# A change to a kernel

A Trainium2 kernel in raw Bass. Each change is traced through the code before it is run; then its result is given, and at the end why.

## The inputs

From the reference program:

~~~python
kernel_name = 'mk_flamingo_gated_d1_seqx_r4_4e4fe0'
~~~

The reference program's inputs, by name, type and shape:

~~~text
x: float32 [2, 1024, 256]
ctx_768: float32 [2, 64, 192]
g_xattn: float32 [1]
g_ffn: float32 [1]
L0_xattn_g_x: float32 [256]
L0_xattn_b_x: float32 [256]
L0_xattn_g_c: float32 [192]
L0_xattn_b_c: float32 [192]
L0_xattn_Wq: float32 [256, 1024]
L0_xattn_Wk: float32 [192, 1024]
L0_xattn_Wv: float32 [192, 1024]
L0_xattn_Wo: float32 [1024, 256]
L0_ffn_router_w: float32 [256, 8]
L0_ffn_router_b: float32 [8]
L0_ffn_w1: float32 [8, 256, 512]
L0_ffn_b1: float32 [8, 512]
L0_ffn_w2: float32 [8, 512, 256]
L0_ffn_b2: float32 [8, 256]
L0_ffn_sw1: float32 [2, 256, 512]
L0_ffn_sb1: float32 [2, 512]
L0_ffn_sw2: float32 [2, 512, 256]
L0_ffn_sb2: float32 [2, 256]
~~~

## The kernel

This version passes the check below. Parts that the changes do not touch are left out, as marked.

~~~python
import numpy as np
import concourse.bass as bass
from concourse import mybir
from contextlib import ExitStack
F32 = mybir.dt.float32
F32R = mybir.dt.float32r
I32 = mybir.dt.int32
U32 = mybir.dt.uint32
ALU = mybir.AluOpType
ACT = mybir.ActivationFunctionType
AX = mybir.AxisListType
P = 128
BATCH, SEQ, D = 2, 1024, 256
TOK = BATCH * SEQ
NT = TOK // P
TPB = SEQ // P
KD = D // P
H, DH, CTX, CDIM = 16, 64, 64, 192
NPAIR = H // 2
HJ = H * CTX
KC, CK = 2, CDIM // 2
E, S, HID = 8, 2, 512
HC = HID // P
SHC = S * HC
TOPK = 2
# ... lines 26 to 31 left out
SUB = 256
TPS = SUB // P
NSUB = TOK // SUB
EARLY = 6
PAIRS = SHC // 2
BANK = 512
INNER = H * DH
EPS = 1e-5
SCALE = 1.0 / np.sqrt(DH)
BIAS_ROWS = E + S
GROUPS = ((0, 4), (4, 8), (8, NT))
RANK_TILES = NT // 2
RANKED = (slice(0, RANK_TILES), slice(RANK_TILES, NT))
LEAD = 4
GROUP_OUT = 4
NAME_TILES = (E - 1) * NT + SLOT_TILES
NAME = 3
IN_FLIGHT = 4
# ... lines 50 to 55 stand in the diff
    st = ExitStack()
    with st:
        def sb(name, shape, dt=F32):
            return st.enter_context(nc.sbuf_tensor(name, shape, dt))
        def sem(name):
            return st.enter_context(nc.semaphore(name))
        psum = st.enter_context(nc.psum_tensor("psum", [P, 8 * BANK], F32))
        bank = [psum[:, i * BANK:(i + 1) * BANK] for i in range(8)]
# ... lines 64 to 67 left out
        HT_WORDS, W_WORDS, SW_WORDS = SHC * SUB, E * HC * D, S * KD * HID
        AT_X = 0
        AT_COLS = AT_X + NT * D
        AT_Y = AT_COLS + 2 * KD * SUB
        AT_YT = AT_Y + 2 * KC * INNER
        AT_W = AT_YT + KD * TOK
        AT_SW = AT_W + 2 * W_WORDS
        AT_STEP = AT_SW + 4 * SW_WORDS
# ... lines 76 to 82 left out
        def at_words(name, shape, word, dt=F32):
            return nc.alloc_sbuf_tensor_at(name, shape, dt, offset=origin + 4 * word)
# ... lines 85 to 90 left out
        A_WORDS = BATCH * KD * HJ
        A = split("A", [P, BATCH, KD, HJ], AT_W, AT_W + A_WORDS)
        VW = split("VW", [P, BATCH, NPAIR, D], AT_W + 2 * A_WORDS, AT_W + 3 * A_WORDS)
# ... lines 94 to 102 left out
        wk_sb = at_words("wk_sb", [P, KC, INNER], AT_Y)
        wv_sb = at_words("wv_sb", [P, KC, INNER], AT_Y + KC * INNER)
# ... lines 105 to 110 stand in the diff
                got.append(at_words(name, shape, word, dt))
                word += int(np.prod(shape[1:]))
                word = -(-word // 8) * 8
            return got, word
        (ctx_sb, cn, cnT, kbd, wqT), end = row_of(AT_W + 2 * A_WORDS, [
# ... lines 116 to 126 stand in the diff
        (vec_rows, cvec_rows, b2_rows, st1, ones, before, iota_e_i, iota_tile_i, iota_slot_i,
         iota_e, iota_tile, iota_slot, oh, chosen, run_a0, run_a1, run_b0, run_b1, run_e0, run_e1, full_tile, tiles_e,  tot, place, picked, pos_f, passed,
         emap_f, first_row, unused, two_u, ends_s, moved, moved_f, val, idx, prob, dif, ex, den, mv1, ve1, ra, rq, rb, r1, mx, sm, rinv, lg, v8, i8), end = row_of(scratch, [
# ... lines 130 to 140 left out
             ("tot", [P, NT, E], F32), ("place", [P, NT, E], F32), ("picked", [P, TOPK, NT, E], F32),
             ("pos_f", [P, TOPK, NT], F32), ("passed", [P, SLOT_TILES, E - 1], F32), ("emap_f", [P, SLOT_TILES], F32), ("first_row", [P, E], F32), ("unused", [P, 2, E], F32), ("two_u", [P, E], F32), ("ends_s", [P, E], F32),
             ("moved", [P, SLOT_TILES, E - 1], F32), ("moved_f", [P, SLOT_TILES], F32),
             ("val", [P, NT, TOPK], F32), ("idx", [P, NT, TOPK], F32), ("prob", [P, TOPK, NT], F32),
# ... lines 145 to 151 stand in the diff
        def shared_buffers(name, cols_at, stage_at):
            return (split(name + "_cols", [P, TPS, KD, P], cols_at, cols_at + KD * SUB),
                    at_words(name + "_stage", [P, 2, 2, SUB], stage_at),
                    split(name + "_hT", [P, SHC, SUB], stage_at + 4 * SUB, stage_at + 4 * SUB + HT_WORDS))
        early = shared_buffers("early", AT_COLS, AT_STEP)
        SUB_WORDS = 2 * KD * SUB + 4 * SUB + 2 * HT_WORDS
        late = shared_buffers("late", AT_W + W_WORDS, AT_W + W_WORDS + 2 * KD * SUB)
# ... lines 159 to 178 left out
        ident = sb("ident", [P, P])
        vec_col, cvec_col = sb("vec_col", [P, NVEC]), sb("cvec_col", [CK, NCVEC])
        sb1_col = vec_col[:, 0:SHC]
        gx_col, bx_col = (vec_col[:, SHC + i * KD:SHC + (i + 1) * KD] for i in range(2))
# ... lines 183 to 189 stand in the diff
        tg = sb("tg", [P, 2])
        half_tg = sb("half_tg", [P, 1])
        minus_half = sb("minus_half", [P, NT])
        eps_col, warm = sb("eps_col", [P, 1]), sb("warm", [P, 1])
# ... lines 194 to 205 left out
        ld_ctx, ld_cvec, ld_v, ld_o, ld_small, ld_gate, ld_b2, rows_moved = (
            sem(n) for n in ("ld_ctx", "ld_cvec", "ld_v", "ld_o", "ld_small", "ld_gate", "ld_b2", "rows_moved"))
        NK = 2
        ld_k = [sem(f"ld_k{i}") for i in range(NK)]
        NX, NQ = 4, 2
        ld_q = [sem(f"ld_q{i}") for i in range(NQ)]
        ld_x = [sem(f"ld_x{i}") for i in range(NX)]
        ld_sw, ld_w1, ld_w2 = (sem(n) for n in ("ld_sw", "ld_w1", "ld_w2"))
        consts, consts_a, counters, zeros_ready, names_filled, rows_zeroed, b2_hi, b2_ready = (
            sem(n) for n in ("consts", "consts_a", "counters", "zeros_ready", "names_filled", "rows_zeroed", "b2_hi",
                             "b2_ready"))
        cmv_ready, cve_ready, crc_ready, cn_ready, cnt_psum, cnt_ready = (
            sem(n) for n in ("cmv_ready", "cve_ready", "crc_ready", "cn_ready", "cnt_psum", "cnt_ready"))
        kv_zeroed, cvec_psum, cvec_ready, vec_psum, vec_ready, kv_psum, kv_ready, wqt_psum, wqt_ready = (
            sem(n) for n in ("kv_zeroed", "cvec_psum", "cvec_ready", "vec_psum", "vec_ready", "kv_psum", "kv_ready",
                             "wqt_psum", "wqt_ready"))
        wqt_act = sem("wqt_act")
        fold_psum, fold_hi, fold_lo, vw_psum, vw_hi, vw_lo = (
            sem(n) for n in ("fold_psum", "fold_hi", "fold_lo", "vw_psum", "vw_hi", "vw_lo"))
        st1_ready, mv1_ready, r1_step, r1_ready, tg_ready, htg_ready = (
            sem(n) for n in ("st1_ready", "mv1_ready", "r1_step", "r1_ready", "tg_ready", "htg_ready"))
        z_ready, zt_psum, xn_raw_ready, xn_hi_ready, xn_ready, s_psum, max_ready, sub_ready, exp_ready = (
            sem(n) for n in ("z_ready", "zt_psum", "xn_raw_ready", "xn_hi_ready", "xn_ready", "s_psum", "max_ready",
                             "sub_ready", "exp_ready"))
        half_ready, sum_ready, rcp_ready, p_ready, pt_psum, pt_hi_ready, pt_lo_ready, o_psum = (
            sem(n) for n in ("half_ready", "sum_ready", "rcp_ready", "p_ready", "pt_psum", "pt_hi_ready", "pt_lo_ready",
                             "o_psum"))
# ... lines 233 to 240 stand in the diff
        route, chosen_ready, count_psum, dif_ready, ex_ready, pos_ready, routed_all = (
            sem(n) for n in ("route", "chosen_ready", "count_psum", "dif_ready", "ex_ready", "pos_ready", "routed_all"))
        first_pair_used = sem("first_pair_used")
        cols_hi, cols_ready, comb_step, cur_ready, sh_psum, sh_raw, sh_hi, sh_lo, acc_psum, acc_free = (
            sem(n) for n in ("cols_hi", "cols_ready", "comb_step", "cur_ready", "sh_psum", "sh_raw",
                             "sh_hi", "sh_lo", "acc_psum", "acc_free"))
        names_ready, weights_kept, scattered = sem("names_ready"), sem("weights_kept"), sem("scattered")
        pair_summed, summed = sem("pair_summed"), sem("summed")
        table_loaded = [sem(f"table_loaded{i}") for i in range(IN_FLIGHT)]
        got = [sem(f"got{i}") for i in range(NT // GROUP_OUT)]
        xsl_loaded = [sem(f"xsl_loaded{i}") for i in range(2)]
        xsl2_loaded = [sem(f"xsl2_loaded{i}") for i in range(2)]
        half_used, sw_moved = (sem(n) for n in ("half_used", "sw_moved"))
        w1_moved = sem("w1_moved")
        xt_psum, xt_hi, xt_lo, b1_ready, h_psum, h_ready, ht_psum, ht_raw, ht_hi, ht_lo, ye_psum, ye_ready = (
            sem(n) for n in ("xt_psum", "xt_hi", "xt_lo", "b1_ready", "h_psum", "h_ready", "ht_psum", "ht_raw", "ht_hi",
                             "ht_lo", "ye_psum", "ye_ready"))
        y_stored = [sem(f"y_stored{i}") for i in range(2)]
        bias_psum = sem("bias_psum")
        out_ready, out_stored = sem("out_ready"), sem("out_stored")
# ... lines 261 to 266 left out
        def at(t):
            return bass.ds(t, 1)
        def peeled(t):
            return isinstance(t, int)
        STEPS = range(-LEAD, NT + 3)
        LOOP0, LOOP1 = LEAD, NT - LEAD
        ROWS_FIRST = (NT - 2, NT - 1, NT)
        TOGETHER = 4
        WQ_BANK, K_BANKS, VEC_BANK = 1, (5, 6), 7
# ... lines 276 to 284 left out
        def attention(eng, step, before={}):
            for i in range(STEPS.start, LOOP0):
                if i in before:
                    before[i]()
# ... lines 289 to 299 stand in the diff
        W1_HI = {1: (0, 1, 2), 2: (3, 4, 5), 3: (6, 7)}
        W2_HI = {3: (1,), 4: (2, 3, 4, 5), 5: (6, 7)}
# ... lines 302 to 324 left out
        def routed(eng, step, double, before={}):
# ... lines 326 to 339 left out
        ACC, LAST_ACC = 6, 2
# ... lines 341 to 347 left out
        def _(sp):
            sp.dma_start(ctx_sb[:, :], ctx.rearrange("b j c -> (b j) c")).then_inc(ld_ctx, 16)
            sp.dma_start(cvec_rows[KC:2 * KC, :], b_c.rearrange("(k p) -> k p", p=CK)).then_inc(ld_cvec, 16)
# ... lines 351 to 363 left out
                         sw1.rearrange("s (k p) n -> p s k n", p=P)).then_inc(ld_sw, 16)
            sp.dma_start(sw_raw[:, SW_WORDS:].rearrange("p (m n) -> p m n", m=SHC),
# ... lines 366 to 374 stand in the diff
            sp.wait_ge(zeros_ready, 3)
            sp.dma_start(names.rearrange("(p j) c -> p j c", p=P), no_names[:, :, :]).then_inc(names_filled, 16)
            def move_rows():
                sp.wait_ge(b2_ready, 1)
                sp.wait_ge(counters, 6)
                for b in range(BLOCKS):
                    for n in range(COPIES):
                        first = b * GAP + n * BIAS_ROWS
                        sp.dma_start(bias_rows[first:first + BIAS_ROWS, :].bitcast(F32),
                                     b2_split[n * GAP:n * GAP + BIAS_ROWS, :].bitcast(F32)).then_inc(rows_moved, 16)
            def keep_y(t):
                sp.wait_ge(y_ready, t + 1)
                sp.dma_start(y_row_tiles[t], ybuf[:, t % 2, :]).then_inc(y_kept[t % 2], 16)
# ... lines 388 to 398 left out
            sp.wait_ge(pos_ready, TOPK * len(RANKED))
            sp.wait_ge(names_filled, 16)
            sp.dma_start(w2_raw[:, :, :, :], w2.rearrange("e (m p) n -> p e m n", p=P)).then_inc(ld_w2, 16)
            sp.wait_ge(scattered, 16 * TOPK * NT)
# ... lines 403 to 438 left out
        def _(pool):
# ... lines 440 to 467 left out
            def twice_first(n_group):
                first, end = GROUPS[n_group]
                g, n = slice(first, end), n_group * 6
                pool.wait_ge(mv1_ready, end)
                nc.gpsimd.tensor_scalar(ve1[:, g], mv1[:, g, 1], EPS, None, ALU.add).then_inc(r1_step, 1)
# ... lines 473 to 476 left out
            def twice_last(n_group):
                first, end = GROUPS[n_group]
# ... lines 479 to 482 left out
                nc.gpsimd.tensor_scalar(rq[:, g], rq[:, g], EPS, None, ALU.add).then_inc(r1_step, 1)
# ... lines 484 to 490 left out
            def beside_last():
# ... lines 492 to 498 stand in the diff
                        pool.wait_ge(mv2_ready, i)
                        nc.gpsimd.tensor_tensor(ve2[:, q:q + 1], mv2[:, q, 1:2], eps_col[:, :], ALU.add).then_inc(ve2_ready, 1)
# ... lines 501 to 564 left out
            def gather(s):
# ... lines 566 to 578 left out
                into, loaded = (xsl3, xsl2_loaded) if d == 0 else (xsl2, xsl2_loaded) if wide(d) else (xsl, xsl_loaded)
# ... lines 580 to 623 left out
        def _(act):
# ... lines 625 to 638 left out
            def blocks(dst, n, src, scale):
                act.wait_ge(kv_psum, n + 1)
                g = n % 2
                src = src[:, :].rearrange("p (c b j) -> p c b j", c=NPAIR // 2, b=BATCH)
                for a in range(2):
                    rows = slice(a * DH, (a + 1) * DH)
                    nc.scalar.activation(dst[rows, g * 4:(g + 1) * 4, :, a * CTX:(a + 1) * CTX], src[rows],
                                         ACT.Copy, scale=float(scale)).then_inc(kv_ready, 1)
# ... lines 647 to 655 left out
            nc.scalar.activation(vec_col[:, :], bank[VEC_BANK][:, 0:NVEC], ACT.Copy).then_inc(vec_ready, 1)
# ... lines 657 to 668 left out
            def values_out(pieces):
                for n in pieces:
                    b, c = VW_ORDER[n]
                    act.wait_ge(vw_psum, n + 1)
                    nc.scalar.activation(VW[0][:, b, c:c + 2, :],
                                         bank[VW_BANKS[n]].rearrange("p (c n) -> p c n", c=2),
                                         ACT.Copy).then_inc(vw_hi, 1)
# ... lines 676 to 682 stand in the diff
                        act.wait_ge(sub_ready, i + 2)
                        nc.scalar.activation(Eb[q][:, :, :], Eb[q][:, :, :], ACT.Exp).then_inc(exp_ready, 1)
# ... lines 685 to 701 left out
                if has(i + 3):
# ... lines 703 to 705 left out
                    for k in range(KD):
                        last = nc.scalar.activation(xn_raw[:, q, k, :], bank[0][:, k * P:(k + 1) * P], ACT.Identity,
                                                    bias=bx_col[:, k:k + 1], scale=gx_col[:, k:k + 1])
# ... lines 709 to 728 stand in the diff
                    act.wait_ge(ld_sw, 32)
                    piece = bass.ds((i - LOOP0) * SW_PIECE, SW_PIECE)
                    nc.scalar.activation(sw_s[0][:, piece], sw_raw[:, piece], ACT.Copy).then_inc(sw_hi_ready, 1)
# ... lines 732 to 734 left out
            def w1_copy(e):
                if e == 0:
                    act.wait_ge(ld_w1, 16)
                nc.scalar.activation(w1_s[0][:, e, :, :], w1_raw[:, e, :, :], ACT.Copy).then_inc(w1_hi_ready, 1)
            W2_FREE = {1: 0, 2: 0, 3: 0, 4: 0, 5: 2, 6: 4, 7: 6, 0: 6}
            def w2_copy(e):
# ... lines 741 to 744 left out
                nc.scalar.activation(w2_s[0][:, e, :, :], w2_raw[:, e, :, :], ACT.Copy).then_inc(w2_hi_ready, 1)
            def activations(j, buffers):
                _, stage, _ = buffers
# ... lines 748 to 751 left out
            def activations_kept(c, j, buffers):
                _, stage, (hT_h, _) = buffers
                act.wait_ge(sh_raw, c * PAIRS + (j + 1))
                nc.scalar.activation(hT_h[:, 2 * j:2 * j + 2, :], stage[:, j % 2, :, :], ACT.Copy).then_inc(sh_hi, 1)
            def shared(c, buffers, pairs=range(PAIRS), copies=(), ahead=None):
                for j in pairs:
                    act.wait_ge(sh_psum, c * PAIRS + (j + 1))
                    if j == PAIRS - 1 and ahead and c > 1:
                        ahead()
                    if not (peeled(c) and (c in (0, LAST) and j < 2)):
                        act.wait_ge(sh_lo, c * PAIRS + (j - 1))
                    activations(j, buffers)
                    activations_kept(c, j, buffers)
                    if j == PAIRS - 1 and ahead and c == 1:
                        ahead()
                    if c == 1:
                        due = copies if j == PAIRS - 1 else ()
                    else:
                        due = copies[2:] if j == PAIRS - 1 else copies[j:j + 1] if j < 2 else ()
                    for copy in due:
                        copy()
# ... lines 773 to 787 left out
            def first_columns():
                act.wait_ge(yt_ready, TPS)
                act.wait_ge(names_filled, 16)
                columns(0, early)
# ... lines 792 to 798 stand in the diff
            warm_gelu()
            def copies(c):
                return ([lambda e=e: w1_copy(e) for e in W1_HI.get(c, ())]
                        + [lambda e=e: w2_copy(e) for e in W2_HI.get(c, ())])
# ... lines 803 to 809 left out
            def output(s, par):
                act.wait_ge(ye_psum, s + 1)
                if not peeled(s) or s >= 2:
                    act.wait_ge(y_stored[par], tiles_before(s, par))
                nc.scalar.activation(ysl[:, par, :], bank[6 + par][:, 0:D], ACT.Identity,
                                     scale=table[:, at(s), 2:3].rearrange("p a c -> p (a c)")).then_inc(ye_ready, 1)
# ... lines 816 to 819 left out
            def step(s, par):
                if s + 1 == DOUBLE0:
                    turned_wide(s + 1, 0)
                elif s + 1 < SLOT_TILES:
                    if s != SINGLE1:
                        turned(s + 1, 1 - par)
                else:
                    act.wait_ge(h_psum, SLOT_TILES)
                    columns(EARLY, late)
                if s == SINGLE1 + 1:
                    output(s - 3, 0)
                    output(s - 2, 1)
                elif s >= 2 and s != SINGLE1:
                    output(s - 2, par)
                act.wait_ge(ht_psum, s + 1 if s < DOUBLE0 else s + 1 - 2 * DOUBLES)
                act.wait_ge(b1_ready, s + 1)
                if s >= 1:
                    act.wait_ge(ht_lo, s)
                for m in range(HC):
                    last = nc.scalar.activation(hr[:, m, :], bank[4 + par][:, m * P:(m + 1) * P], ACT.Gelu,
                                                bias=b1_cur[:, par, m:m + 1])
                last.then_inc(ht_raw, 1)
                act.wait_ge(ht_raw, s + 1)
                if s == SINGLE1:
                    act.wait_ge(half_used, 2 * DOUBLES)
                nc.scalar.activation(hr_hi[:, par, :, :], hr[:, :, :], ACT.Copy).then_inc(ht_hi, 1)
            def double(d, par, s, j):
# ... lines 847 to 853 left out
                def kept(h):
# ... lines 855 to 885 left out
        def _(pe):
# ... lines 887 to 922 left out
            nc.tensor.transpose(bank[VEC_BANK][:, 0:NVEC], vec_rows[:, :], ident[0:NVEC, 0:NVEC]).then_inc(vec_psum, 1)
# ... lines 924 to 945 left out
            def values():
                pe.wait_ge(ld_o, 16)
                for n, (b, c0) in enumerate(VW_ORDER):
                    if n == 0:
                        pe.wait_ge(kv_ready, 6)
                    if VW_BANKS[n] == 0:
                        pe.wait_ge(xn_raw_ready, 2)
# ... lines 953 to 956 left out
                    for u in range(2):
                        last = nc.tensor.matmul(bank[VW_BANKS[n]][:, u * D:(u + 1) * D],
                                                vbd[:, c0 + u, b, :], wo_sb[:, c0 + u, :], start=True, stop=True)
# ... lines 960 to 966 stand in the diff
                        for c in range(NPAIR):
# ... lines 968 to 971 left out
                            if c == NPAIR // 2 and (fixed is None or i >= 2):
                                pe.wait_ge(yt_ready, i - 1)
                            last = nc.tensor.transpose(bank[6 + c // 4][:, (c % 4) * P:(c % 4 + 1) * P],
                                                       Eb[par][:, 2 * c:2 * c + 2, :].rearrange("p h j -> p (h j)"), ident[:, :])
                            if c % 4 == 3:
                                last.then_inc(pt_psum, 1)
# ... lines 978 to 985 stand in the diff
                            last = nc.tensor.transpose(bank[0][:, k * P:(k + 1) * P], zbuf[:, q, k * P:(k + 1) * P], ident[:, :])
                        last.then_inc(zt_psum, 1)
                def scores_ahead(halves=range(2)):
                    if has(i + 2):
# ... lines 990 to 1021 left out
                if fixed == NT - 2:
                    first_counts()
# ... lines 1024 to 1041 stand in the diff
                    for p_part, v_part in parts:
                        for c in range(NPAIR):
                            last = nc.tensor.matmul(bank[1][:, 0:D], p_part[:, c, :],
                                                    v_part[:, at(b), c, :].rearrange("p b n -> p (b n)"),
                                                    start=start and n == 0, stop=stop and n == NPAIR - 1)
                            n += 1
                    return last
                if has(i):
# ... lines 1050 to 1056 stand in the diff
                if fixed == NT:
                    hidden_first(4)
                    project_first(0, range(1))
                if has(i - 1):
                    pe.wait_ge(y_ready, i)
                    for k in range(KD):
                        last = nc.tensor.transpose(bank[7][:, k * P:(k + 1) * P], ybuf[:, q, k * P:(k + 1) * P], ident[:, :])
# ... lines 1064 to 1072 stand in the diff
                for j, us in parts or [(j, range(2)) for j in pairs]:
                    if (not peeled(c) or c >= 1) and 0 in us:
                        pe.wait_ge(sh_raw, (c - 1) * PAIRS + (j + 1))
# ... lines 1076 to 1092 left out
            def projection(buffers, acc):
# ... lines 1094 to 1105 left out
                def add_bias(turn, slot):
                    pe.wait_ge(cur_ready, turn_of(turn) + 1)
# ... lines 1108 to 1111 left out
            def project(c, buffers, with_bias=True, with_later=False, acc=ACC, bias=None, ahead=None):
                products, hT_h, hT_l, add_bias = projection(buffers, acc)
                turn, slot = bias or (c, 0)
                if acc == ACC:
                    pe.wait_ge(acc_free, c * TPS + TPS)
                for j in range(PAIRS):
                    if j == PAIRS - 1 and ahead:
                        ahead()
                    pe.wait_ge(sh_hi, c * PAIRS + (j + 1))
# ... lines 1121 to 1125 left out
                    if j >= 1:
                        pe.wait_ge(sh_lo, c * PAIRS + j)
                        products(j - 1, hT_l, sw2_s[0:1])
                pe.wait_ge(sh_lo, c * PAIRS + PAIRS)
# ... lines 1130 to 1151 left out
            def project_first_rest(j, tiles):
                pe.wait_ge(sh_lo, j + 1)
                products(j, hT_l, sw2_s[0:1], tiles=tiles)
            products, hT_h, hT_l, _ = projection(early, ACC)
# ... lines 1156 to 1161 stand in the diff
            for j in range(2, PAIRS):
                pe.wait_ge(sh_lo, j + 1)
                products(j, hT_l, sw2_s[0:1], stop=(j == PAIRS - 1))
# ... lines 1165 to 1175 left out
            def turn(s, par):
# ... lines 1177 to 1244 left out
            def step(s, par):
                pe.wait_ge(xt_lo, s + 1)
                if s < DOUBLE0:
                    if s >= 2:
                        pe.wait_ge(h_ready, s - 1)
                elif s < SINGLE1 + 2:
                    pe.wait_ge(ht_raw, s - 3)
                else:
                    pe.wait_ge(h_ready, s - 1 - 2 * DOUBLES)
                n, e = 0, expert(s)
                for x_part, w_part in ((xsT_hi, w1_s[0]), (xsT_hi, w1_s[1]), (xsT_lo, w1_s[0])):
                    for k in range(KD):
                        last = nc.tensor.matmul(bank[2 + par][:, :], x_part[:, k, :],
                                                w_part[:, at(e), k, :].rearrange("p e n -> p (e n)"),
                                                start=(n == 0), stop=(n == 3 * KD - 1))
                        n += 1
                last.then_inc(h_psum, 1)
                if s + 1 < SLOT_TILES:
                    fetch(s + 1, entry(s + 1))
                    if s + 1 == DOUBLE0:
                        turn_wide(xsl3, xsl2_loaded, 16, s + 1, 0)
                    else:
                        turn(s + 1, 1 - par)
                if s == SINGLE1 + 1:
                    give_wide(s - 3, 1)
                elif s >= 2 and s != SINGLE1:
                    if s == 2:
                        pe.wait_ge(w2_ready, E)
                        pe.wait_ge(acc_free, EARLY * TPS + 2)
                    give(s - 2, par, s - 2)
                if s < 2:
                    left_of_last_early(s)
                pe.wait_ge(h_ready, s + 1 if s < DOUBLE0 else s + 1 - 2 * DOUBLES)
                if s >= 2:
                    pe.wait_ge(ht_raw, s - 1)
                for m in range(HC):
                    last = nc.tensor.transpose(bank[4 + par][:, m * P:(m + 1) * P], hs[:, m * P:(m + 1) * P], ident[:, :])
                last.then_inc(ht_psum, 1)
# ... lines 1283 to 1320 left out
            pe.wait_ge(sh_raw, EARLY * PAIRS)
# ... lines 1322 to 1329 left out
            project(EARLY, late)
            pe.wait_ge(sh_raw, LAST * PAIRS + TPS)
            project(LAST, final, acc=LAST_ACC, bias=(EARLY, 1))
        @block.vector
# ... lines 1334 to 1339 stand in the diff
            nc.vector.bn_aggr(mvc[:, :], stc[:, :]).then_inc(cmv_ready, 1)
            dve.wait_ge(crc_ready, 1)
# ... lines 1342 to 1344 left out
            def rank_tables():
# ... lines 1346 to 1348 left out
                dve.wait_ge(cnt_psum, KC)
                nc.vector.tensor_scalar(cnT[0:CK, 1, :], bank[CN_BANKS[1]][0:CK, 0:P], gc_col[:, 1:2], bc_col[:, 1:2],
                                        ALU.mult, ALU.add).then_inc(cnt_ready, 1)
# ... lines 1352 to 1370 left out
            for n in WQ_DVE:
                dve.wait_ge(wqt_psum, n + 1)
                src = bank[WQ_BANK + n].rearrange("p (c k n) -> p c k n", c=2, k=KD)
                nc.vector.tensor_copy(wqT[:, n * 2:(n + 1) * 2, :, :], src).then_inc(wqt_ready, 1)
# ... lines 1375 to 1388 left out
            def values_rest(pieces):
                for n in pieces:
# ... lines 1391 to 1393 left out
                    nc.vector.tensor_tensor(VW[1][:, b, c:c + 2, :], bank[VW_BANKS[n]].rearrange("p (c n) -> p c n", c=2),
                                            VW[0][:, b, c:c + 2, :].bitcast(F32), ALU.subtract).then_inc(vw_lo, 1)
            def small_things():
                dve.wait_ge(ld_b2, (2 + 2 * COPIES) * 16)
                nc.vector.tensor_copy(b2_split[:, :], b2_rows[:, :]).then_inc(b2_hi, 1)
                dve.wait_ge(b2_hi, 1)
                r = slice(2 * GAP, 3 * GAP)
                nc.vector.tensor_tensor(b2_split[r, :], b2_rows[r, :], b2_split[r, :].bitcast(F32), ALU.subtract
                                        ).then_inc(b2_ready, 1)
# ... lines 1403 to 1409 stand in the diff
                    if has(i - 1):
                        dve.wait_ge(r2_ready, i)
                        if fixed is None or i >= 3:
                            dve.wait_ge(yt_psum, i - 2)
                            dve.wait_ge(y_kept[q], tiles_before(i - 1, q))
                        row = xs_all[:, at(i - 1), :].rearrange("p a d -> p (a d)")
                        nc.vector.tensor_scalar(ybuf[:, q, :], row, mv2[:, q, 0:1], r2[:, q:q + 1], ALU.subtract, ALU.mult
                                                ).then_inc(y_ready, 1)
                def maximum():
                    if has(i + 2):
# ... lines 1420 to 1433 stand in the diff
                    if fixed == LOOP0 - 1:
                        dve.wait_ge(r1_ready, len(GROUPS))
                    if fixed is None or i >= -2:
# ... lines 1437 to 1451 left out
                if has(i):
                    dve.wait_ge(pt_psum, i * 2 + 2)
                    dve.wait_ge(pt_hi_ready, i + 1)
                    nc.vector.tensor_tensor(pt_lo[:, :, :], psum[:, 6 * BANK:8 * BANK].rearrange("p (c n) -> p c n", c=NPAIR),
                                            pt_hi[:, :, :].bitcast(F32), ALU.subtract).then_inc(pt_lo_ready, 1)
# ... lines 1457 to 1464 left out
                if has(i + 1):
                    alone()
                    dve.wait_ge(half_ready, i + 2)
                    nc.vector.tensor_reduce(sm[:, q, :], half_sum[:, :, :], AX.X, ALU.add).then_inc(sum_ready, 1)
                    dve.wait_ge(sum_ready, i + 2)
                    nc.vector.reciprocal(rinv[:, q, :], sm[:, q, :]).then_inc(rcp_ready, 1)
# ... lines 1471 to 1473 left out
                if not turn and fixed not in ROWS_FIRST:
# ... lines 1475 to 1498 stand in the diff
            def link(ins):
# ... lines 1500 to 1507 left out
            def hidden_rest(c, j, buffers):
                _, stage, (hT_h, hT_l) = buffers
                dve.wait_ge(sh_hi, c * PAIRS + (j + 1))
# ... lines 1511 to 1513 left out
            def choose(n):
# ... lines 1515 to 1521 stand in the diff
                                                 idx[:, g, k].unsqueeze(2).broadcast_to([P, RANK_TILES, E]), ALU.is_equal))
                nc.vector.tensor_tensor(chosen[:, g, :], oh[:, 0, g, :], oh[:, 1, g, :], ALU.add).then_inc(chosen_ready, 1)
            def weigh(n):
# ... lines 1525 to 1529 left out
                if n == 0:
                    dve.wait_ge(names_ready, 2 * TOPK)
# ... lines 1532 to 1569 left out
            def bias_weights(c, *later):
                tiles = [comb[:, bass.ds(b * TPS, TPS), :] for b in (c, *later)]
# ... lines 1572 to 1596 left out
            def add_later(c):
                dve.wait_ge(bias_psum, c - DELAY + 1)
                for t in range(TPS):
                    row = xs_all[:, at((c - DELAY) * TPS + t), :].rearrange("p a d -> p (a d)")
                    nc.vector.scalar_tensor_tensor(row, bank[1][:, t * D:(t + 1) * D], half_tg[:, 0:1], row, ALU.mult,
# ... lines 1602 to 1607 stand in the diff
            dve.wait_ge(htg_ready, 1)
            for t in range(TPS):
# ... lines 1610 to 1717 left out
            def step(s, par):
                if s != SINGLE1:
                    bias_and_hidden(s, par)
                if s + 1 < SLOT_TILES:
                    fetch(s + 1, entry(s + 1))
                    if s + 1 == DOUBLE0:
                        turned_wide(s + 1, 0)
                    else:
                        turned(s + 1, 1 - par)
                if s >= 1 and s != SINGLE1:
                    hidden_left(s - 1, 1 - par)
                if s == DOUBLE0 - 3:
                    dve.wait_ge(sw_moved, 16)
                    dve.wait_ge(ht_psum, 1)
                    dve.wait_ge(w1_ready, E)
                    fetch(2, entry(tile_of(0)))
                    move_weights(0, 0)
                    move_weights(0, 1)
                if s == DOUBLE0 - 2:
                    fetch(3, entry(tile_of(1)))
                    move_weights(1, 0)
                if s == DOUBLE0 - 1:
                    move_weights(1, 1)
                if s + 1 == SLOT_TILES:
                    columns_rest(EARLY, late)
# ... lines 1743 to 1819 left out
~~~

## The check

Each version is built for the chip and then run in the instruction-level simulator with its race detector on. The run must end, and the outputs must be finite and agree with the reference within bounds. A version can fail by a data race, a semaphore race, a deadlock, NaN or inf, wrong values, a read of memory that it has not written, or a refusal by the build. The simulator fills memory that was never written with NaN and refuses most reads of bytes that still belong to an earlier tile.

## Change 1, to the kernel above

~~~diff
--- before.py
+++ after.py
@@ -50,6 +50,7 @@
 BACK = 4
 COPIES = 3
 GAP = 32
+GATED = P // GAP
 BLOCKS = P // GAP
 def build(nc, x, ctx, g_xattn, g_ffn, g_x, b_x, g_c, b_c, Wq, Wk, Wv, Wo,
           router_w, router_b, w1, b1, w2, b2, sw1, sb1, sw2, sb2, out):
@@ -105,6 +106,9 @@
         wq_sb = at_words("wq_sb", [P, KD, INNER], AT_YT)
         wo_sb = at_words("wo_sb", [P, NPAIR, D], AT_YT + KD * INNER)
         b2_split = at_words("b2_split", [COPIES * GAP, D], AT_Y, F32R)
+        yTb = at_words("yTb", [P, GATED, KD, P], AT_Y + D)
+        gate_cols = at_words("gate_cols", [P, P], AT_Y + D + GATED * KD * P)
+        assert D + (GATED * KD + 1) * P <= KC * INNER
         def row_of(word, specs):
             got = []
             for name, shape, dt in specs:
@@ -116,11 +120,11 @@
             ("ctx_sb", [P, CDIM], F32), ("cn", [P, CDIM], F32), ("cnT", [P, KC, P], F32),
             ("kbd", [P, NPAIR, BATCH, P], F32), ("wqT", [P, NPAIR, KD, P], F32)])
         assert end <= AT_W + 4 * A_WORDS
-        (Eb0, Eb1, half_sum, zbuf, xn_raw, xn_hi, xn_lo, pt_hi, pt_lo, ybuf, yTb, vbd), scratch = row_of(AT_STEP, [
+        (Eb0, Eb1, half_sum, zbuf, xn_raw, xn_hi, xn_lo, pt_hi, pt_lo, ybuf, vbd), scratch = row_of(AT_STEP, [
             ("Eb0", [P, H, CTX], F32), ("Eb1", [P, H, CTX], F32), ("half_sum", [P, H, CTX // 2], F32),
             ("zbuf", [P, 2, D], F32), ("xn_raw", [P, 2, KD, P], F32), ("xn_hi", [P, 2, KD, P], F32R),
             ("xn_lo", [P, 2, KD, P], F32R), ("pt_hi", [P, NPAIR, P], F32R), ("pt_lo", [P, NPAIR, P], F32R),
-            ("ybuf", [P, 2, D], F32), ("yTb", [P, 2, KD, P], F32), ("vbd", [P, NPAIR, BATCH, P], F32)])
+            ("ybuf", [P, 2, D], F32), ("vbd", [P, NPAIR, BATCH, P], F32)])
         Eb = (Eb0, Eb1)
         NVEC, NCVEC = SHC + 2 * KD + E * HC, 2 * KC
         PADT, PADE = RANK_TILES // 2, E // 2
@@ -145,7 +149,7 @@
              ("dif", [P, NT], F32), ("ex", [P, NT], F32), ("den", [P, NT], F32),
              ("mv1", [P, NT, 2], F32), ("ve1", [P, NT], F32), ("ra", [P, NT], F32), ("rq", [P, NT], F32),
              ("rb", [P, NT], F32), ("r1", [P, NT], F32), ("mx", [P, 2, H], F32), ("sm", [P, 2, H], F32),
-             ("rinv", [P, 2, H], F32), ("lg", [P, 2, E], F32), ("v8", [P, 2, 8], F32), ("i8", [P, 2, 8], U32)])
+             ("rinv", [P, 2, H], F32), ("lg", [P, GATED, E], F32), ("v8", [P, GATED, 8], F32), ("i8", [P, GATED, 8], U32)])
         assert AT_W2 <= scratch and end <= END, (scratch, end, END)
         run_t, run_e = ((run_a0, run_a1), (run_b0, run_b1)), (run_e0, run_e1)
         ohp = picked
@@ -183,7 +187,7 @@
         gc_col, bc_col = (cvec_col[:, i * KC:(i + 1) * KC] for i in range(2))
         b1_col = vec_col[:, NVEC - E * HC:]
         b1_cur = sb("b1_cur", [P, 2, HC])
-        rw_sb = sb("rw_sb", [P, KD, E])
+        rw_sb = sb("rw_sb", [P, KD, GAP])
         rb_bc = sb("rb_bc", [P, E])
         bias_rows = sb("bias_rows", [P, D], F32R)
         gate = sb("gate", [P, 2])
@@ -233,8 +237,9 @@
         x1_ready, st2_ready, mv2_ready, ve2_ready, r2_ready, y_ready = (
             sem(n) for n in ("x1_ready", "st2_ready", "mv2_ready", "ve2_ready", "r2_ready", "y_ready"))
         y_kept = [sem(f"y_kept{i}") for i in range(2)]
-        yt_psum, yt_ready, l_psum, l_ready, val_ready, idx_ready, top_kept = (
-            sem(n) for n in ("yt_psum", "yt_ready", "l_psum", "l_ready", "val_ready", "idx_ready", "top_kept"))
+        yt_psum, yt_ready, gates_psum, gates_kept, l_psum, l_ready, val_ready, idx_ready, top_kept = (
+            sem(n) for n in ("yt_psum", "yt_ready", "gates_psum", "gates_kept", "l_psum", "l_ready", "val_ready",
+                             "idx_ready", "top_kept"))
         sw_hi_ready, sw_ready, w1_hi_ready, w1_ready, w2_hi_ready, w2_ready = (
             sem(n) for n in ("sw_hi_ready", "sw_ready", "w1_hi_ready", "w1_ready", "w2_hi_ready", "w2_ready"))
         tables_ready, rank_read, runs_ready = sem("tables_ready"), sem("rank_read"), sem("runs_ready")
@@ -289,11 +294,30 @@
                 step(i, i % 2, lambda t: 0 <= t < NT, i)
             with eng.Fori(0, (LOOP1 - LOOP0) // TOGETHER) as j:
                 for u in range(TOGETHER):
-                    step(LOOP0 + u + j * TOGETHER, u % 2, lambda t: True, None, u == 0)
+                    step(LOOP0 + u + j * TOGETHER, u % 2, lambda t: True, None, u == 0, u, j)
             for i in range(LOOP1, STEPS.stop):
                 if i in before:
                     before[i]()
                 step(i, i % 2, lambda t: 0 <= t < NT, i)
+        LATE_GATES = {LOOP1 + 1: (2, LOOP1 - 4, GATED), LOOP1 + 3: (3, LOOP1, 2), LOOP1 + 5: (4, LOOP1 + 2, 2)}
+        LAST_GATES = len(LATE_GATES) + 1
+        assert LOOP0 == TOGETHER == GATED and LOOP1 == LOOP0 + 2 * TOGETHER and NT == LOOP1 + 4
+        def gated(i, fixed, u, j):
+            return (j, i - 5, GATED) if u == 1 else LATE_GATES.get(fixed)
+        def slot(t, u):
+            return t % GATED if peeled(t) else (u - 1) % GATED
+        def lower(n):
+            return 0 if peeled(n) and n == LAST_GATES else 6
+        def turned_to(n):
+            return (0, P) if peeled(n) and n > 2 else (1, D)
+        def topped(i, fixed, u, j):
+            if fixed is None:
+                return (j, i - u - LOOP0 + 2 * (u - 2), 2 * (u - 2), u == 3) if u >= 2 else None
+            for step_of, (n, first, tiles) in LATE_GATES.items():
+                if n < LAST_GATES and 1 <= fixed - step_of <= tiles // 2:
+                    m = 2 * (fixed - step_of - 1)
+                    return n, first + m, m, m + 2 == tiles
+            return None
         SW_PIECES = LOOP1 - LOOP0
         SW_PIECE = 2 * SW_WORDS // SW_PIECES
         SPLIT = 2
@@ -366,9 +390,9 @@
                          sw2.rearrange("s (m p) n -> p (s m) n", p=P)).then_inc(ld_sw, 16)
             sp.dma_start(gate[:, 0:1], g_xattn.partition_broadcast(P)).then_inc(ld_gate, 16)
             sp.dma_start(gate[:, 1:2], g_ffn.partition_broadcast(P)).then_inc(ld_gate, 16)
-            sp.dma_start(rw_sb[:, :, :], router_w.rearrange("(k p) e -> p k e", p=P)).then_inc(ld_b2, 16)
             sp.dma_start(rb_bc[:, :], router_b.partition_broadcast(P)).then_inc(ld_b2, 16)
-            sp.wait_ge(rows_zeroed, 1)
+            sp.wait_ge(rows_zeroed, 2)
+            sp.dma_start(rw_sb[:, :, 0:E], router_w.rearrange("(k p) e -> p k e", p=P)).then_inc(ld_b2, 16)
             for n in range(COPIES):
                 sp.dma_start(b2_rows[n * GAP:n * GAP + E, :], b2).then_inc(ld_b2, 16)
                 sp.dma_start(b2_rows[n * GAP + E:n * GAP + BIAS_ROWS, :], sb2).then_inc(ld_b2, 16)
@@ -492,7 +516,7 @@
                 columns_rest(0)
             nc.gpsimd.memset(vbd[:, :, :, :], 0.0).then_inc(kv_zeroed, 1)
             twice(0)
-            def step(i, par, has, fixed, turn=False):
+            def step(i, par, has, fixed, turn=False, u=None, j=None):
                 q = 1 - par
                 def scale_rows():
                     if has(i - 1):
@@ -676,7 +700,7 @@
             def gates():
                 act.wait_ge(ld_gate, 32)
                 nc.scalar.activation(tg[:, :], gate[:, :], ACT.Tanh).then_inc(tg_ready, 1)
-            def step(i, par, has, fixed, turn=False):
+            def step(i, par, has, fixed, turn=False, u=None, j=None):
                 q = 1 - par
                 def exponentials():
                     if has(i + 1):
@@ -709,20 +733,18 @@
                     last.then_inc(xn_raw_ready, 1)
                     act.wait_ge(xn_raw_ready, i + 4)
                     nc.scalar.activation(xn_hi[:, q, :, :], xn_raw[:, q, :, :], ACT.Copy).then_inc(xn_hi_ready, 1)
-                if has(i - 3):
-                    act.wait_ge(idx_ready, i - 2)
-                    nc.scalar.activation(val[:, at(i - 3), :].rearrange("p a k -> p (a k)"), v8[:, q, 0:TOPK], ACT.Copy
-                                         ).then_inc(top_kept, 1)
-                    nc.scalar.activation(idx[:, at(i - 3), :].rearrange("p a k -> p (a k)"), i8[:, q, 0:TOPK], ACT.Copy
-                                         ).then_inc(top_kept, 1)
                 if fixed == NT - 1:
                     activations_kept(0, 0, early)
+                due = gated(i, fixed, u, j)
+                if due:
+                    n, _, tiles = due
+                    act.wait_ge(gates_psum, n + 1)
+                    nc.scalar.activation(gate_cols[0:tiles * GAP, :], bank[lower(n)][0:tiles * GAP, 0:P], ACT.Copy
+                                         ).then_inc(gates_kept, 1)
                 if has(i - 1):
                     act.wait_ge(yt_psum, i)
-                    if fixed is None or i >= 3:
-                        act.wait_ge(l_psum, i - 2)
                     src = bank[7][:, 0:D].rearrange("p (k n) -> p k n", k=KD)
-                    nc.scalar.activation(yTb[:, q, :, :], src, ACT.Copy)
+                    nc.scalar.activation(yTb[:, slot(i - 1, u), :, :], src, ACT.Copy)
                     nc.scalar.activation(yT[:, at(i - 1), :, :].rearrange("p a k n -> p (a k) n"), src, ACT.Copy
                                          ).then_inc(yt_ready, 1)
                 if fixed is None:
@@ -792,7 +814,8 @@
             attention(act, step, {-3: fold_all_out, -2: values_blocks,
                                   NT - 3: exponent_and_columns, NT - 1: first_pair,
                                   NT: lambda: shared(0, early, range(1, 2)),
-                                  NT + 1: lambda: shared(0, early, range(2, PAIRS))})
+                                  NT + 1: lambda: shared(0, early, range(2, 3)),
+                                  NT + 2: lambda: shared(0, early, range(3, PAIRS))})
             act.wait_ge(yt_ready, NT)
             columns(1, early)
             exponent(1)
@@ -960,7 +983,7 @@
                     last.then_inc(vw_psum, 1)
                 pe.wait_ge(vw_lo, VW_BANKS.index(0) + 1)
                 pe.wait_ge(ld_b2, (2 + 2 * COPIES) * 16)
-            def step(i, par, has, fixed, turn=False):
+            def step(i, par, has, fixed, turn=False, u=None, j=None):
                 q = 1 - par
                 def weights():
                     if has(i):
@@ -978,8 +1001,6 @@
                 def columns_ahead():
                     if has(i + 3):
                         pe.wait_ge(z_ready, i + 4)
-                        if fixed is None or i >= 3:
-                            pe.wait_ge(l_ready, i - 2)
                         if fixed is None or i >= -2:
                             pe.wait_ge(xn_raw_ready, i + 3)
                         for k in range(KD):
@@ -1024,18 +1045,16 @@
                     hidden_first(0)
                 if fixed == NT:
                     hidden_first(3)
-                if has(i - 2):
-                    pe.wait_ge(yt_ready, i - 1)
-                    if has(i + 3):
-                        pe.wait_ge(xn_raw_ready, i + 4)
-                    if fixed is not None and i >= 3:
-                        pe.wait_ge(l_ready, i - 2)
-                    for k in range(KD):
-                        last = nc.tensor.matmul(bank[0][:, 0:E], yTb[:, par, k, :], rw_sb[:, k, :],
-                                                start=(k == 0), stop=(k == KD - 1))
-                    last.then_inc(l_psum, 1)
                 if fixed == NT - 1:
                     hidden_first(2)
+                def gates_of(n, first, tiles):
+                    for k in range(KD):
+                        for m in range(tiles):
+                            last = nc.tensor.matmul(bank[lower(n)][m * GAP:(m + 1) * GAP, 0:P], rw_sb[:, k, :],
+                                                    yTb[:, first % GATED + m if peeled(first) else m, k, :],
+                                                    start=(k == 0), stop=(k == KD - 1), tile_position=(0, m * GAP))
+                    last.then_inc(gates_psum, 1)
+                due = gated(i, fixed, u, j)
                 def output(parts, start, stop):
                     b = i // TPB
                     n = 0
@@ -1050,7 +1069,14 @@
                     pe.wait_ge(pt_hi_ready, i + 1)
                     if fixed is None or i >= 1:
                         pe.wait_ge(x1_ready, i)
-                    output(((pt_hi, VW[0]), (pt_hi, VW[1])), True, False)
+                    if u == 2 or fixed == LOOP1 + 2:
+                        pe.wait_ge(l_ready, 3 if j is None else j + 1)
+                    output(((pt_hi, VW[0]),), True, False)
+                    if due:
+                        pe.wait_ge(pt_lo_ready, i + 1)
+                    output(((pt_hi, VW[1]),), False, False)
+                    if due:
+                        gates_of(*due)
                     pe.wait_ge(pt_lo_ready, i + 1)
                     if fixed == 1 or not has(i + 2):
                         output(((pt_lo, VW[0]),), False, True).then_inc(o_psum, 1)
@@ -1064,9 +1090,20 @@
                     last.then_inc(yt_psum, 1)
                 if has(i) and has(i + 2) and fixed != 1:
                     output(((pt_lo, VW[0]),), False, True).then_inc(o_psum, 1)
+                if due and fixed != LOOP1 + 5:
+                    gates_back(due[0], due[2])
                 if fixed == NT:
                     project_first(1, range(1))
                     project_first_rest(0, range(1))
+                if fixed == LOOP1 + 5:
+                    pe.wait_ge(yt_ready, NT)
+                    pe.wait_ge(l_ready, LAST_GATES)
+                    gates_of(*due)
+            def gates_back(n, tiles):
+                into, at_col = turned_to(n)
+                pe.wait_ge(gates_kept, n + 1)
+                nc.tensor.transpose(bank[into][:, at_col:at_col + tiles * GAP], gate_cols[0:tiles * GAP, :],
+                                    ident[0:tiles * GAP, 0:tiles * GAP]).then_inc(l_psum, 1)
             def hidden(c, buffers, pairs=range(PAIRS), parts=None):
                 (cols_h, cols_l), _, _ = buffers
                 pe.wait_ge(cols_ready, c + 1)
@@ -1156,6 +1193,7 @@
             attention(pe, step, {-3: fold_all, -2: value_heads, -1: values})
             for j in range(2):
                 project_first(j, range(1, TPS))
+            gates_back(LAST_GATES, 2)
             for j in range(2, PAIRS):
                 project_first(j, range(TPS))
                 project_first_rest(j - 2, range(1, TPS) if j == 2 else range(TPS))
@@ -1334,6 +1372,7 @@
         def _(dve):
             dve.sem_inc(acc_free, 2)
             nc.vector.memset(b2_rows[:, :], 0.0).then_inc(rows_zeroed, 1)
+            nc.vector.memset(rw_sb[:, :, :], 0.0).then_inc(rows_zeroed, 1)
             dve.wait_ge(ld_ctx, 16)
             nc.vector.bn_stats(stc[:, :], ctx_sb[:, :]).then_inc(cmv_ready, 1)
             dve.wait_ge(cmv_ready, 1)
@@ -1403,7 +1442,7 @@
                 nc.vector.tensor_scalar(half_tg[:, :], tg[:, 1:2], 1.0 / S, None, ALU.mult).then_inc(htg_ready, 1)
             def alone():
                 dve.wait_ge(consts, 2)
-            def step(i, par, has, fixed, turn=False):
+            def step(i, par, has, fixed, turn=False, u=None, j=None):
                 q = 1 - par
                 scores = psum[:, (2 + 2 * par) * BANK:(4 + 2 * par) * BANK].rearrange("p (h j) -> p h j", h=H)
                 def rows():
@@ -1420,14 +1459,20 @@
                         alone()
                         dve.wait_ge(s_psum, i + 3)
                         nc.vector.tensor_reduce(mx[:, par, :], scores, AX.X, ALU.max).then_inc(max_ready, 1)
+                late = LATE_GATES.get(fixed - 1) if fixed is not None else None
+                chosen_from = j if u == 2 else late[0] if late and late[0] < LAST_GATES else None
                 if has(i - 1):
                     dve.wait_ge(o_psum, i)
+                    if u == 2 or fixed == LOOP1 + 2:
+                        dve.wait_ge(l_psum, chosen_from + 1)
                     row = xs_all[:, at(i - 1), :].rearrange("p a d -> p (a d)")
                     nc.vector.scalar_tensor_tensor(row, bank[1][:, 0:D], tg[:, 0:1], row, ALU.mult, ALU.add
                                                    ).then_inc(x1_ready, 1)
                     alone()
                     dve.wait_ge(x1_ready, i)
                     nc.vector.bn_stats(st2[:, q, :], row).then_inc(st2_ready, 1)
+                if chosen_from is not None:
+                    logits(chosen_from, late[2] if late else GATED)
                 if has(i + 4):
                     if fixed == 0:
                         dve.wait_ge(r1_ready, 2)
@@ -1475,24 +1520,38 @@
                     rows()
                 if fixed != 0:
                     maximum()
-                if has(i - 2):
-                    if fixed is None or i >= 4:
-                        dve.wait_ge(top_kept, 2 * i - 6)
-                    dve.wait_ge(l_psum, i - 1)
-                    nc.vector.tensor_tensor(lg[:, par, :], bank[0][:, 0:E], rb_bc[:, :], ALU.add).then_inc(l_ready, 1)
-                    alone()
-                    dve.wait_ge(l_ready, i - 1)
-                    nc.vector.max(v8[:, par, :], lg[:, par, :]).then_inc(val_ready, 1)
+                tops = topped(i, fixed, u, j)
+                if tops:
+                    largest(*tops[0:3])
                 if has(i + 2):
                     dve.wait_ge(max_ready, i + 3)
                     if fixed is None or i >= 0:
                         dve.wait_ge(pt_psum, i * 2 + 2)
                     nc.vector.tensor_tensor(Eb[par][:, :, :], scores, mx[:, par, :].unsqueeze(2).broadcast_to([P, H, CTX]),
                                             ALU.subtract).then_inc(sub_ready, 1)
-                if has(i - 2):
-                    alone()
-                    dve.wait_ge(val_ready, i - 1)
-                    nc.vector.max_index(i8[:, par, :], v8[:, par, :], lg[:, par, :]).then_inc(idx_ready, 1)
+                if tops:
+                    where_largest(*tops)
+            def logits(n, tiles):
+                from_bank, at_col = turned_to(n)
+                dve.wait_ge(l_psum, n + 1)
+                src = bank[from_bank][:, at_col:at_col + tiles * GAP].rearrange("p (m g) -> p m g", g=GAP)[:, :, 0:E]
+                nc.vector.tensor_tensor(lg[:, 0:tiles, :], src, rb_bc[:, :].unsqueeze(1).broadcast_to([P, tiles, E]), ALU.add
+                                        ).then_inc(l_ready, 1)
+            def largest(n, first, m):
+                alone()
+                dve.wait_ge(l_ready, n + 1)
+                for v in (m, m + 1):
+                    nc.vector.max(v8[:, v, :], lg[:, v, :]).then_inc(val_ready, 1)
+            def where_largest(n, first, m, kept):
+                alone()
+                dve.wait_ge(val_ready, first + 2)
+                for v in (m, m + 1):
+                    nc.vector.max_index(i8[:, v, :], v8[:, v, :], lg[:, v, :]).then_inc(idx_ready, 1)
+                if kept:
+                    tiles = bass.ds(first - m, m + 2)
+                    dve.wait_ge(idx_ready, first + 2)
+                    nc.vector.tensor_copy(val[:, tiles, :], v8[:, 0:m + 2, 0:TOPK]).then_inc(top_kept, 1)
+                    nc.vector.tensor_copy(idx[:, tiles, :], i8[:, 0:m + 2, 0:TOPK]).then_inc(top_kept, 1)
             fold_rest(0)
             dve.wait_ge(r1_ready, 1)
             count = [0]
@@ -1515,7 +1574,7 @@
                 g = RANKED[n]
                 if n == 0:
                     dve.wait_ge(tables_ready, TABLES)
-                dve.wait_ge(top_kept, 2 * (n + 1) * RANK_TILES)
+                dve.wait_ge(top_kept, 2 * (2 if n == 0 else LAST_GATES + 1))
                 nc.vector.tensor_tensor(dif[:, g], val[:, g, 1], val[:, g, 0], ALU.subtract).then_inc(dif_ready, 1)
                 for k in range(TOPK):
                     link(nc.vector.tensor_tensor(oh[:, k, g, :], iota_e[:, :].unsqueeze(1).broadcast_to([P, RANK_TILES, E]),
@@ -1602,6 +1661,9 @@
                                                    ALU.add)
             hidden_rest(0, 2, early)
             hidden_rest(0, 3, early)
+            logits(LAST_GATES, 2)
+            largest(LAST_GATES, NT - 2, 0)
+            where_largest(LAST_GATES, NT - 2, 0, True)
             columns_rest(1, early)
             choose(1)
             weigh(1)
~~~

### Trace

**1. The hunks in order.**
- Constant `GATED = P // GAP` = 4.
- `yTb` moves to `AT_Y + D` with four slots; `gate_cols` is new behind it.
- The AT_STEP row loses `yTb`, so `vbd` and scratch shift down.
- `lg`, `v8`, `i8` get four slots.
- `rw_sb` becomes [P, KD, 32].
- Semaphores `gates_psum` and `gates_kept` are added.
- `attention` passes `u, j`; helpers `gated`, `slot`, `lower`, `turned_to`, `topped` are added.
- SP: the `rw_sb` load waits for `rows_zeroed` 2.
- Pool: signature only.
- ACT: `val`/`idx` copies go, a gate copy comes in, the `yTb` slot changes, `shared(0)` is split over NT+1 and NT+2.
- PE: gate matmuls are grouped with weights stationary (bank 6 or 0), then transposed to bank 1 or 0; the `l_ready` waits move.
- DVE: `rw_sb` memset, `logits`, `largest`, `where_largest`, new `top_kept` counts, and the last group after `hidden_rest(0, 3)`.

**2. Schedule numbers.** NT = 16, steps run -4..18, LOOP0 = 4, LOOP1 = 12. `gated` with u == 1 gives i = 5+4j: (0, tiles 0-3) at step 5 and (1, tiles 4-7) at step 9. `LATE_GATES` is {13: (2, 8, 4), 15: (3, 12, 2), 17: (4, 14, 2)}. All sixteen tiles are covered once. The assert holds (12 = 4+8, 16 = 12+4). In the loop `peeled(first)` is false, so slots are m; peeled first = 8, 12, 14 gives slots 0-3, 0-1, 2-3.

**3. Space.** `yTb` takes 4*2*128 = 1024 words, `gate_cols` 128, and 256+1152 = 1408 ≤ 2048. Both lie over `wk_sb`, clear of `b2_split` (256 words at AT_Y) and of `wv_sb`. Does ACT's first `yTb` write (step 1) follow the last `wk_sb` read? ACT's `blocks` waits `act.wait_ge(kv_psum, n + 1)` before step 1, and PE issued the key products in order, so yes. The row shrinks by 512 words, while `lg`, `v8`, `i8` add 16+16+16 = 48. Whether `assert AT_W2 <= scratch` survives depends on AT_W2, whose definition is left out. Other tenants of AT_Y among lines 159-178 are not visible either.

**4. `rw_sb`.** Could the DMA land before the memset? SP waits `rows_zeroed` 2, one increment from each DVE memset. The `ld_b2` total stays 2+6 transfers, so `(2 + 2 * COPIES) * 16` still holds. Columns 8..31 are zero, hence each gate matmul writes 32 finite rows.

**5. Gate matmul legality.** Stationary [128, 32], moving [128, 128], output partitions m*32..m*32+31, tile column m*32. The Trainium skill (TensorE: Matmul & The Clock Gate) wants the column tile to equal the output's start partition at 0/32/64/96: it does. Four groups are open together in one bank with `start=(k == 0)` for each m. The PSUM page says a first matmul clears only bank × quadrant, and groups in different quadrants are independent. The sums survive.

**6. `yTb` read after write.** At step 5, PE has passed `pe.wait_ge(yt_ready, i - 1)` = 4, so tiles 0-3 are copied. Step 9 gives 8, step 13 gives 12, step 15 gives 14 (tiles 12 and 13 present). Step 17 has no tile, so it waits `yt_ready` NT explicitly.

**7. `yTb` write after read.** ACT writes tile 4 to slot 0 at step 5, after `act.wait_ge(gates_psum, n + 1)` = 1. Tile 8 at step 9 follows 2; tile 12 at step 13 follows 3. Tiles 14 and 15 overwrite 10 and 11, read by group 2. The removed `l_psum` wait is fully replaced. In the loop `slot` gives (u-1)%4: step 4 gives 3, step 5 gives 0, step 7 gives 2, matching tile % 4.

**8. Bank 6.** `gates_of` at step 5 overwrites bank 6, which held transposed probabilities. ACT's `pt_hi` read is covered by `pt_hi_ready` i+1, and DVE's `pt_lo` read by the added `if due: pe.wait_ge(pt_lo_ready, i + 1)`. ACT then reads bank 6, and the next PE write there follows `gates_back`, which waits `gates_kept`. At step 15 the same wait precedes step 16's `project_first`. For n = 4 `lower` gives bank 0, avoiding the accumulator.

**9. Bank 1.** `gates_back(0)` writes columns 256:384 at the end of PE step 5, after `o_psum` was incremented. Can DVE read columns 0:256 at step 6 meanwhile? That would be a same-bank conflict. DVE adds `if u == 2 or fixed == LOOP1 + 2: dve.wait_ge(l_psum, chosen_from + 1)` before that read. In the other direction, PE step 6 waits `l_ready` j+1 before its starting output matmul; step 14 waits 3. The preceding tile's read is covered by `x1_ready` i. Ordered both ways for n = 0, 1, 2.

**10. Bank 0.** `turned_to(3)` is (0, 128). The column transposes end at step 12 and ACT's read of them is behind `xn_ready`. DVE reads at step 16; `gates_of(4)` waits `l_ready` 4. Its result is copied by ACT, then `gates_back(4)` waits `gates_kept` 5 and writes columns 128:192. Who writes bank 0 next, while DVE's last `logits` reads? No printed PE line waits `l_ready` 5. `choose(1)` follows on DVE, so anything behind `chosen_ready` is safe; the banks of `hidden` and of the counts are in lines left out. The old code also used bank 0 for gates beside `hidden_first(2)` and `(3)`, which points to other banks for hidden. This stays open.

**11. Deadlock.** PE step 5 needs `pt_lo_ready` 6; DVE step 5 reaches it from `o_psum` 5 and `pt_hi_ready` 6, both behind it. `gates_back` needs ACT's copy, placed where ACT formerly waited `yt_psum` i, so nothing of PE step 6 is needed. DVE step 6 needs `l_psum` 1 from PE step 5, and PE step 6 needs DVE's `logits` of step 6, which comes after `x1` of tile 5. No circle. Tail: ACT step 17 waits `gates_psum` 5; PE step 17 waits `yt_ready` 16 (ACT step 16) and `l_ready` 4 (DVE step 16, fed by PE step 15). ACT then does `shared` j = 3 before step 18, which exists, and DVE's `hidden_rest(0, 3)` gets `sh_hi` 4. PE's `gates_back(4)` needs only ACT step 17. It drains.

**12. Top-k on DVE.** Loop u = 2: first = 4j, m = 0; u = 3: first = 4j+2, m = 2, kept, `ds(4j, 4)`. Late: step 14 (8, m 0), step 15 (10, m 2, kept), step 16 (12, m 0, kept), tail (14, kept). `val_ready` and `idx_ready` count one per tile, so first+2 is exact each time. `lg` is rewritten at steps 10, 14, 16, after the `max_index` calls of steps 7, 11, 15. Both copies read behind their waits. `top_kept` is 4 after group 1 and 10 after group 4, equal to 2*2 and 2*(LAST_GATES+1).

**13. Layout of the logits.** The transpose turns row m*32+e, column token into partition token, column m*32+e. `src` takes [:, m, 0:E], and `rb_bc` is broadcast to [P, tiles, E]. It is one PSUM input, a legal form. `gate_cols` is rewritten only after a later `gates_psum`, issued by PE after the earlier transpose.

**14. Output split.** `output` called separately restarts n at 0, but `start` is true only in the first call and `stop` only in the last, so the accumulation group is intact.

**15. Weighing.** No printed line yields a race, a circle or a wrong index. The riskiest new access is the transpose into bank 1 beside DVE's row read, closed by the added `l_psum` wait at u == 2 and step 14. The residue is unseen bank 0 and AT_Y users. The forecast is a pass.

Verdict before the run: it passes the check (chance of passing: 77 in 100).

### Result

The version failed with a data race.

~~~text
PsumBankConflict: PSUM bank conflict (core 0): PE WRITE(psum) and the earlier Activation READ(psum) both use PSUM bank 7, partitions 0-31, and nothing orders them: the earlier instruction is Activation instruction #180 and engine PE is only synchronized with Activation instructions through #178.
Prior Instruction I-1853 : ACT Activation out=[dt.float32@yT_51_set+3584:[[4096, 128], [1, 256]]] in=[dt.float32@psum_set+3584:[[4096, 128], [1, 256]], 0, 1, 0] func=ActivationFunctionType.Copy  update:S[yt_ready]++1
Current Instruction I-3767 :  PE Matmult wait:S[y_ready]>=16 out=[dt.float32@psum_set+3584:[[4096, 128], [1, 128]]] in=[dt.float32@ident_set:[[128, 128], [1, 128]], dt.float32@ybuf_87_set+256:[[512, 128], [1, 128]]] start_tensor_calc=True stop_tensor_calc=True is_transpose=True tile_size=(128, 128) tile_position=(0, 0) 
~~~

## Trying a fix

The prior instruction is ACT's copy of `bank[7]` into `yT` at offset 3584. A tile takes `KD` * `P` = 256 words, so this is tile 14, copied at step 15, and it raises `yt_ready` to 15. The current instruction is the first transpose of `ybuf` into bank 7 behind `y_ready` 16, so PE is at step 16, on tile 15. Up to step 15 the probability transposes order this reuse by `pe.wait_ge(yt_ready, i - 1)`. They appear to run only for an existing tile i, and tile 16 does not exist. At step 16 only the deleted `if has(i - 2)` block waited for `yt_ready` 15. A repair must order PE behind that read. Waiting just before the transposes covers bank 7 and leaves the regrouped gates alone. At step 17 `yt_ready` `NT` is awaited before later work, so the printed code shows no second gap of this kind.

~~~diff
--- before.py
+++ after.py
@@ -1086,4 +1086,6 @@
                 if has(i - 1):
                     pe.wait_ge(y_ready, i)
+                    if not has(i):
+                        pe.wait_ge(yt_ready, i - 1)
                     for k in range(KD):
                         last = nc.tensor.transpose(bank[7][:, k * P:(k + 1) * P], ybuf[:, q, k * P:(k + 1) * P], ident[:, :])
~~~

The wait is added only at step 16, with count 15. ACT reaches that count at step 15, needing `yt_psum` 15 and `gates_psum` 4, both issued by PE at step 15, so no circle arises. No space or loop count changes. The remaining risk is a second fault hidden behind this one: DVE's final `logits` read of bank 0, or an order that the deleted `l_ready` and `idx_ready` waits gave to left-out lines. A pass is more likely than not. Chance of passing: 80 in 100.

The patched version passed the check.

The pass confirms that the wait for `yt_ready` 15 at step 16 closes the reported conflict; the patched version was not run on a chip. It cures the fault. It gives up only PE's freedom to start these transposes before ACT's copy of tile 14, which the kernel did not have before the change. That the probability transposes need tile i is printed: their loop stands directly under `if has(i):` in `weights`. The feared second fault did not show.

## Why change 1 failed

The Trainium skill's PSUM page gives the rule: two engines in one bank and quadrant at once raise `PSUM_COLLISION`, and nothing stalls them. Before the change, the first wait of PE's `if has(i - 2):` block ordered ACT's read of bank 7 before the transposes of step 16. A late ACT copy on a chip could also read tile 15 in place of tile 14. That harm depends on timing and is not run.

The trace in hindsight. No step visited bank 7 under the y transposes. Step 1 described the PE hunk as grouped matmuls and moved `l_ready` waits, and never listed the deleted `pe.wait_ge(yt_ready, i - 1)`. Step 6 used the surviving wait of the same text, correctly, for steps 5, 9, 13 and 15, where tile i exists. It did not ask what the deleted copy had ordered at step 16. Step 7 checked only the removed `l_psum` wait.

The printed code pointed to the gap. `weights` opens with `if has(i):`, while the transpose into `bank[7]` is under `if has(i - 1):`, so i = 16 runs the second without the wait in the first. Step 17's `pe.wait_ge(yt_ready, NT)` comes one step too late. Step 15's claim that no printed line yields a race was therefore false.

Step 12 omitted the tail rewrite of `lg`. That is harmless, because it follows the `idx_ready` wait in the `where_largest` of step 16 on DVE. The bank 0 question left open in step 10 was not reported in either run, and the patched version passed.

To carry over. When a change deletes a block from a software-pipelined step, list every wait in it and find, for each step that ran it, what still orders each reused buffer or PSUM bank. A wait of the same text under a narrower `has(...)` condition does not cover the steps that this condition leaves out.
